# A change to a kernel

A Trainium2 kernel in Tile. Each change is traced through the code before it is run; then its result is given, and at the end why.

## The inputs

From the reference program:

~~~python
kernel_name = 'mk_gps_d1_gnn_r8_0d03de'
~~~

The reference program's inputs, by name, type and shape:

~~~text
x: float32 [6250, 256]
src: int32 [100000]
dst: int32 [100000]
L0_gnn_W1: float32 [256, 256]
L0_gnn_b1: float32 [256]
L0_gnn_W2: float32 [256, 256]
L0_gnn_b2: float32 [256]
L0_mix_kln_weight: float32 [8, 1, 32]
L0_mix_kln_bias: float32 [8, 1, 32]
L0_mix_vln_weight: float32 [8, 1, 32]
L0_mix_vln_bias: float32 [8, 1, 32]
L0_ffn_gate_w: float32 [256, 8]
L0_ffn_gate_b: float32 [8]
L0_ffn_w1: float32 [8, 256, 1024]
L0_ffn_b1: float32 [8, 1024]
L0_ffn_w2: float32 [8, 1024, 256]
L0_ffn_b2: float32 [8, 256]
~~~

## The kernel

This version passes the check below. Parts that the changes do not touch are left out, as marked.

~~~python
from contextlib import ExitStack
import concourse.bass as bass
import concourse.tile as tile
from concourse import mybir
from concourse._compat import with_exitstack
F32 = mybir.dt.float32
BF16 = mybir.dt.bfloat16
F32R = mybir.dt.float32r
I32 = mybir.dt.int32
AF = mybir.ActivationFunctionType
OP = mybir.AluOpType
AX = mybir.AxisListType
ET = mybir.EngineType
P = 128
N = 6250
D = 256
NT = 49
LAST = N - (NT - 1) * P
G = 7
NG = NT // G
DZ = 2 * D
DW = DZ + 2
E_N = 100000
KTOP = 1 << 30
SR, SG = 98, 8
SW = SG * P
REM = E_N - (SR - 1) * SW
PSRC = 54 * P
PAD = 224.0
NB = NT
J0 = 24
JP = J0 // 2
NC = JP + 1
GT = 9
GE = GT * P
NW = NB * NC
BW = 256
NK = (NW + P) // P
NKB = -(-NK * P // NC)
SRT = (SR + 2) * SW
NSC = (E_N + P - 1) // P
AW = D + 2
RW = 2 * D + 2
NOV = (NT + 1) * P
H, HC = 8, 32
NE, F = 8, 1024
FC = F // P
CAP = 977
SLOTS = NE * CAP
CT = (CAP + P - 1) // P
CLAST = CAP - (CT - 1) * P
EPS = 1e-5
NZ = 16
MIX = 0.6
NR = 3
FMAX = 3.4028234663852886e38
def rows(t):
    return P if t < NT - 1 else LAST
@with_exitstack
def gnn_mix_moe_kernel(ctx: ExitStack, tc: tile.TileContext, x, src, dst, w1t, b1g, w2t, b2g,
                       kw, kb, vw, vb, gate_w, gate_b, fw1, fb1, fw2, fb2, out):
    nc = tc.nc
    dram = ctx.enter_context(tc.tile_pool(name="dram", bufs=1, space=bass.MemoryType.DRAM))
    z_d = dram.tile([NT * P, DZ], F32, name="z_d")
    srt_d = dram.tile([SRT], I32, name="srt_d")
    half_d = dram.tile([SR * SW // BW, BW], F32, name="half_d")
    low_d = dram.tile([NKB * NC], I32, name="low_d")
    st_d = dram.tile([64 * NC, 1], I32, name="st_d")
    ovf_d = dram.tile([NOV, AW], F32, name="ovf_d")
    buf_d = dram.tile([SLOTS + NT * P, RW], F32, name="buf_d")
    const = ctx.enter_context(tc.tile_pool(name="const", bufs=1))
    jp = const.tile([P, P], I32, name="jp")
    nc.gpsimd.iota(jp, pattern=[[1, P]], base=0, channel_multiplier=-1)
    ident = const.tile([P, P], F32, name="ident")
    nc.vector.tensor_scalar(ident, jp, 0.0, None, op0=OP.is_equal)
    before = const.tile([P, P], BF16, name="before")
    nc.vector.tensor_scalar(before, jp, 0.0, None, op0=OP.is_gt)
    minus = const.tile([P, P], F32R, name="minus")
    nc.vector.tensor_scalar(minus, ident, -1.0, None, op0=OP.mult)
    ones_b = const.tile([P, P], BF16, name="ones_b")
    nc.vector.memset(ones_b, 1.0)
    ones_f = const.tile([P, P], F32, name="ones_f")
    nc.vector.memset(ones_f, 1.0)
    iot = const.tile([P, 2 * P], I32, name="iot")
    nc.gpsimd.iota(iot, pattern=[[1, 2 * P]], base=0, channel_multiplier=0)
    lane = const.tile([P, P], F32, name="lane")
    nc.vector.tensor_copy(lane, iot[:, :P])
    rev = const.tile([P, NE], F32, name="rev")
    nc.vector.tensor_scalar(rev, iot[:, :NE], -1.0, float(NE), op0=OP.mult, op1=OP.add)
    tok_i = const.tile([P, NT], I32, name="tok_i")
    nc.gpsimd.iota(tok_i, pattern=[[P, NT]], base=SLOTS, channel_multiplier=1)
    tok = const.tile([P, NT], F32, name="tok")
    nc.vector.tensor_copy(tok, tok_i)
    num = const.tile([P, NT], F32, name="num")
    nc.vector.tensor_scalar(num, tok, -float(SLOTS), None, op0=OP.add)
    eps = const.tile([P, 1], F32, name="eps")
    nc.vector.memset(eps, EPS)
    mv1 = const.tile([P, NT, 2], F32, name="mv1")
    rs1 = const.tile([P, NT], F32, name="rs1")
    nm1 = const.tile([P, NT], F32, name="nm1")
    st_r = const.tile([1, NW + 1], I32, name="st_r")
    nscan = const.tile([1, 1], I32, name="nscan")
    gw = const.tile([P, 2, NE], F32, name="gw")
    gb = const.tile([P, NE], F32, name="gb")
    fb1_s = const.tile([P, NE * FC], F32, name="fb1_s")
    wc = const.tile([P, 2, D], F32, name="wc")
    bias = const.tile([P, D], F32, name="bias")
    kwc = const.tile([P, 2], F32, name="kwc")
    kbc = const.tile([P, 2], F32, name="kbc")
    vwr = const.tile([P, D], F32, name="vwr")
    vbr = const.tile([P, D], F32, name="vbr")
    zs_ = ExitStack()
    z_p = zs_.enter_context(tc.tile_pool(name="z", bufs=1))
    z_s = z_p.tile([P, J0, DW], F32R, name="z_s")
    def load_x(t, t0, n):
        full = n if t0 + n < NT else n - 1
        if full < n:
            nc.vector.memset(t[:, n - 1, :], 0.0)
        if full:
            nc.sync.dma_start(t[:, :full, :],
                              x[t0 * P:(t0 + full) * P, :].rearrange("(t p) d -> p t d", p=P))
        if full < n:
            nc.sync.dma_start(t[:LAST, n - 1, :], x[(NT - 1) * P:, :])
    with tc.tile_pool(name="early", bufs=1) as ep, tc.tile_pool(name="work", bufs=2) as wp, \
            tc.tile_pool(name="eps", bufs=1, space=bass.MemoryType.PSUM) as pp:
        s_i = ep.tile([SR, SW], I32, name="s_i")
        d_i = ep.tile([SR, SW], I32, name="d_i")
# ... lines 128 to 132 left out
        w2s = ep.tile([P, 2, D], F32, name="w2s")
# ... lines 134 to 136 left out
        bias2 = ep.tile([P, D], F32, name="bias2")
# ... lines 138 to 145 left out
        nc.scalar.dma_start(fb1_s, fb1)
        zero = ep.tile([P, RW], F32, name="zero")
        nc.gpsimd.memset(zero, 0.0)
        nc.gpsimd.memset(zero[:, RW - 1:], float(NT * P))
        nz = SLOTS // P
        nc.scalar.dma_start(buf_d[:nz * P, :].rearrange("(t p) d -> p t d", p=P),
                            zero[:, None, :].to_broadcast([P, nz, RW]))
        nc.scalar.dma_start(buf_d[nz * P:SLOTS, :], zero[:SLOTS - nz * P, :])
        nc.scalar.dma_start(ovf_d.rearrange("(t p) d -> p t d", p=P),
                            zero[:, None, :AW].to_broadcast([P, NT + 1, AW]))
        padk = ep.tile([2, SW], F32, name="padk")
# ... lines 157 to 159 left out
        kx = ep.tile([SR, SW], F32, name="kx")
        ky = ep.tile([SR, SW], F32, name="ky")
# ... lines 162 to 167 left out
        less_mean = ep.tile([P, P], F32, name="less_mean")
# ... lines 169 to 172 left out
        vu = ep.tile([P, G * 2, P + 1], F32, name="vu")
        nc.gpsimd.memset(vu[:, :, P:], 1.0)
        vh = vu[:, :, :P].rearrange("p k (h e) -> p k h e", e=HC)
        pS = pp.tile([P, 2, P + 2], F32, name="pS")
        xs, us = [], []
        def finish(g, u):
            nc.scalar.activation(vu[:, :, :P], u, AF.Square)
            hs = [P, G * 2, P // HC]
            sd = wp.tile(hs, F32, name="sd")
# ... lines 182 to 190 left out
        def mixer():
            for g in range(NG):
                gs = slice(g * G, (g + 1) * G)
                for n in range(len(xs), min(g + 3, NG)):
                    xs.append(wp.tile([P, G, D], F32, name="xg", bufs=3))
                    load_x(xs[n], n * G, G)
                xg = xs[g]
                st6 = wp.tile([P, G, 6], F32, name="st6")
# ... lines 199 to 206 left out
                u = ep.tile([P, G * 2, P], F32, name="u", bufs=2)
                for t in range(G):
# ... lines 209 to 212 left out
                    zr = z_s[:, tt, :] if tt < J0 else wp.tile([P, DW], F32R, name="zr", bufs=3)
                    xn = wp.tile([P, D], F32, name="xn")
                    nc.scalar.activation(xn, xg[:, t, :], AF.Identity, scale=rs1[:, tt:tt + 1],
                                         bias=nm1[:, tt:tt + 1])
                    pT = pp.tile([P, 2, P], F32, name="pT")
                    for c in range(2):
                        nc.tensor.transpose(pT[:, c, :], xn[:, c * P:(c + 1) * P], ident)
                    xT = wp.tile([P, 2, P], F32, name="xT")
                    nc.scalar.copy(xT, pT)
                    pz = pp.tile([P, D], F32, name="pz", bufs=2)
# ... lines 223 to 228 left out
                    pu = pp.tile([P, 2, P], F32, name="pz", bufs=2)
# ... lines 230 to 238 left out
        def tick():
            nonlocal due
            due += MIX
            while due >= 1:
                due -= 1
                next(pieces, None)
        cur, oth = kx, ky
        HS = SW // 2
        halves = (slice(0, HS), slice(HS, SW))
        def pairs(a, b, j, mirror=False):
            a = a.rearrange("r (m q) -> r m q", q=2 * j)
            b = b.rearrange("r (m q) -> r m q", q=2 * j)
            lo, hi = a[:, :, :j], a[:, :, j:]
            if mirror:
                hi = hi[:, :, ::-1]
            nc.vector.tensor_tensor(b[:, :, :j], lo, hi, op=OP.min)
            nc.vector.tensor_tensor(b[:, :, j:], lo, hi, op=OP.max)
        def step(j, mirror=False):
            nonlocal cur, oth
            pairs(cur, oth, j, mirror)
            cur, oth = oth, cur
            tick()
        def last_steps():
            nonlocal cur, oth
            for hf in halves:
                a, b = cur, oth
                for j in (4, 2, 1):
                    pairs(a[:, hf], b[:, hf], j)
                    a, b = b, a
                tick()
            cur, oth = oth, cur
# ... lines 270 to 274 left out
        def class_starts():
# ... lines 276 to 279 left out
            heads = wp.tile([SR, SR, SW // BW], F32, name="heads", bufs=1)
# ... lines 281 to 283 left out
            pf = pp.tile([P, SG, P], F32, name="pn")
            pf = pf.rearrange("p g r -> p (g r)")[:, :nq]
            nc.tensor.matmul(pf, ones_f[:SR, :], heads.rearrange("r a g -> r (a g)"), start=True, stop=True)
            below = wp.tile([P, NK, nq], BF16, name="below", bufs=1)
            nc.vector.tensor_tensor(below, pf[:, None, :].to_broadcast([P, NK, nq]),
                                    lowk[:, :, None].to_broadcast([P, NK, nq]), op=OP.is_lt)
            blk = wp.tile([P, 2, NK], F32, name="blk", bufs=1)
# ... lines 291 to 293 left out
            bi = wp.tile([P, 2, NK], I32, name="bi", bufs=1)
            nc.vector.tensor_copy(bi[:, 0, :], blk[:, 0, :])
            nc.vector.tensor_scalar(bi[:, 1, :], blk[:, 1, :], float(na), None, op0=OP.add)
            at = wp.tile([P, 2, NK], F32, name="at", bufs=1)
            for h in range(2):
                kb = wp.tile([P, NK, BW], F32, name="kb", bufs=1)
# ... lines 300 to 306 left out
            st_i = wp.tile([P, NK], I32, name="st_i", bufs=1)
# ... lines 308 to 311 left out
            size = wp.tile([1, NB, NC], F32, name="size", bufs=1)
            nc.vector.tensor_tensor(size.rearrange("o b c -> o (b c)"), st_r[:, 1:], st_r[:, :NW], op=OP.subtract)
            nc.vector.tensor_scalar(size[:, :, NC - 1:], size[:, :, NC - 1:], float(P - GE), None, op0=OP.add)
            most = wp.tile([1, 1], F32, name="most", bufs=1)
            nc.vector.tensor_reduce(most, size.rearrange("o b c -> o (b c)"), AX.X, OP.max)
            nc.vector.tensor_scalar(nscan, most, float(P), float(NSC), op0=OP.is_gt, op1=OP.mult)
        low_i = ep.tile([NKB, NC], I32, name="low_i")
        nc.gpsimd.iota(low_i, pattern=[[1, NC]], base=0, channel_multiplier=32)
        nc.vector.tensor_scalar(low_i, low_i, 15, KTOP, op0=OP.logical_shift_left, op1=OP.bitwise_or)
        nc.sync.dma_start(low_d.rearrange("(b c) -> b c", c=NC), low_i)
        lowk = ep.tile([P, NK], F32, name="lowk")
        nc.sync.dma_start(lowk.bitcast(I32), low_d[:NK * P].rearrange("(p k) -> p k", k=NK))
        for q in range(1, 8):
            B = 1 << q
            h = B // 2
            pn = pp.tile([P, SG, P], F32, name="pn")
            pr = pp.tile([P, SG, P], F32, name="pr")
# ... lines 329 to 334 left out
            c, o = (ep.tile([P, SG, SR], F32, name=f"c{i}") for i in range(2))
            low = wp.tile([P, SG, 64], F32, name="low", bufs=1)
# ... lines 337 to 379 left out
            pt = pp.tile([P, SG, P], F32, name="pn")
            lo = wp.tile([SR, SG, P // 2], F32, name="lo", bufs=1)
# ... lines 382 to 400 left out
        for _ in pieces:
            pass
        nc.vector.tensor_add(bias, bias, bias2)
        for c in range(2):
            cs = slice(c * P, (c + 1) * P)
            kwc1, kbc1 = kwc[:, c:c + 1], kbc[:, c:c + 1]
            su = ep.tile([P, P], F32, name="su")
            nc.vector.tensor_scalar(su, ones_f, pS[:, c, P:P + 1], None, op0=OP.mult)
            psr = pp.tile([P, P], F32, name="pz", bufs=2)
            nc.tensor.matmul(psr, su, ident, start=True, stop=True)
            a = ep.tile([P, P], F32, name=f"a{c}")
# ... lines 412 to 414 left out
            k1 = ep.tile([P, 2], F32, name=f"k1{c}")
# ... lines 416 to 424 left out
        for r0, r1 in ((0, 96), (96, SR)):
            nc.sync.dma_start(srt_d[r0 * SW:r1 * SW].rearrange("(r w) -> r w", w=SW), cur.bitcast(I32)[r0:r1])
    def add_rows(ps, lhsT, z, first, last):
        nc.tensor.matmul(ps[:, :AW], lhsT, z[:, D:], start=first, stop=False, skip_group_check=True)
        nc.tensor.matmul(ps[:, :D], lhsT, z[:, :D], start=False, stop=last, skip_group_check=True)
    nit = nc.values_load(nscan[0:1, 0:1], min_val=0, max_val=NSC,
                         skip_runtime_bounds_check_because="zero or NSC by its arithmetic")
    with tc.tile_pool(name="over", bufs=1) as op, \
            tc.tile_pool(name="ops", bufs=1, space=bass.MemoryType.PSUM) as pp:
        own = op.tile([P, 1], I32, name="own")
        nc.gpsimd.iota(own, pattern=[[0, 1]], base=NT * P, channel_multiplier=1)
        ownf = op.tile([P, 1], F32, name="ownf")
        nc.vector.tensor_copy(ownf, own)
        rank = op.tile([P, 1], F32, name="rank")
        nc.vector.tensor_scalar(rank, ownf, -float(NT * P), None, op0=OP.add)
        with tc.For_i(0, nit) as i:
            key = op.tile([P, 1], I32, name="key")
            nc.sync.dma_start(key, srt_d[bass.ds(i * P, P)].rearrange("(p o) -> p o", o=1))
            ngb = op.tile([P, 1], I32, name="ngb")
            nc.vector.tensor_scalar(ngb, key, 7, (1 << 13) - 1, op0=OP.logical_shift_right, op1=OP.bitwise_and)
            bk = op.tile([P, 1], I32, name="bk")
            nc.vector.tensor_scalar(bk, key, 20, 63, op0=OP.logical_shift_right, op1=OP.bitwise_and)
            sr = op.tile([P, 1], I32, name="sr")
            nc.vector.tensor_scalar(sr, key, P - 1, None, op0=OP.bitwise_and)
            nc.vector.scalar_tensor_tensor(sr, bk, float(P), sr, op0=OP.mult, op1=OP.add)
            cl = op.tile([P, 1], I32, name="cl")
            nc.vector.tensor_scalar(cl, ngb, 8, None, op0=OP.logical_shift_right)
            cf = op.tile([P, 1], F32, name="cf")
            nc.vector.tensor_scalar(cf, cl, float(NC - 1), None, op0=OP.min)
            room = op.tile([P, 1], F32, name="room")
# ... lines 455 to 457 left out
            first = op.tile([P, 1], I32, name="first")
# ... lines 459 to 461 left out
            on = op.tile([P, 1], F32, name="on")
            nc.vector.tensor_tensor(on, room, rank, op=OP.is_le)
            real = op.tile([P, 1], F32, name="real")
            nc.vector.tensor_scalar(real, sr, float(NT * P), None, op0=OP.is_lt)
            nc.vector.tensor_mul(on, on, real)
            tf = op.tile([P, 1], F32, name="tf")
# ... lines 468 to 470 left out
            ti = op.tile([P, 1], I32, name="ti")
            nc.vector.tensor_copy(ti, tf)
            wide = op.tile([P, P], F32, name="wide")
            nc.vector.tensor_scalar(wide, ones_f, tf, None, op0=OP.mult)
            pw = pp.tile([P, P], F32, name="pw")
            nc.tensor.transpose(pw, wide, ident)
            eqo = op.tile([P, P], F32R, name="eqo")
            nc.vector.tensor_scalar(eqo, pw, tf, None, op0=OP.is_equal)
            zo = op.tile([P, DW], F32R, name="zo")
# ... lines 480 to 482 left out
            po = pp.tile([P, AW], F32, name="po")
            add_rows(po, eqo, zo, True, True)
            so = op.tile([P, AW], F32, name="so")
# ... lines 486 to 491 left out
    def expert_weights(e):
        wp = wgt[e % 2]
        w1e = wp.tile([P, 2, F], F32, name="w1e")
        nc.scalar.dma_start(w1e, fw1[e].rearrange("(c p) f -> p c f", p=P))
        w2e = wp.tile([P, FC, D], F32, name="w2e")
        nc.scalar.dma_start(w2e, fw2[e].rearrange("(c p) d -> p c d", p=P))
        b2e = wp.tile([P, D], F32, name="b2e")
        nc.scalar.dma_start(b2e, fb2[e:e + 1, :].to_broadcast([P, D]))
        return w1e, w2e, b2e
    with tc.tile_pool(name="gather", bufs=1) as ap_, tc.tile_pool(name="gwork", bufs=2) as wp, \
            tc.tile_pool(name="gps", bufs=1, space=bass.MemoryType.PSUM) as pp:
        tl_ = ExitStack()
        lane_p = pp.tile([P, 2 * P], F32, name="lane_p")
        nc.vector.tensor_copy(lane_p, iot)
        base = ap_.tile([P, NW], I32, name="base")
        nc.gpsimd.iota(base, pattern=[[32, NB], [1, NC]], base=0, channel_multiplier=0)
        nc.vector.tensor_scalar(base, base, 15, KTOP, op0=OP.logical_shift_left, op1=OP.bitwise_or)
# ... lines 509 to 511 left out
        def windows(b):
            n = batch_of[b]
            i = b - batches[n][0]
            if not i:
                keys[n] = (ap_.tile([P, G, GT], I32, name="kg", bufs=2),
                           ap_.tile([G * NC, P], I32, name="kc", bufs=2))
# ... lines 518 to 524 left out
        def decode(n_):
            b0, nb = batches[n_]
            kg, kc = keys.pop(n_)
            idx = ap_.tile([P, G, GT], I32, name="idx", bufs=2)
            nc.vector.tensor_scalar(idx[:, :nb], kg[:, :nb], 7, (1 << 13) - 1, op0=OP.logical_shift_right,
                                    op1=OP.bitwise_and)
            pk = pp.tile([P, G * NC], F32, name="pc", bufs=2)
            n = nb * NC
            nc.tensor.transpose(pk[:, :n], kc.bitcast(F32)[:n], ident[:n, :n])
            ci = ap_.tile([P, G * NC], I32, name="ci", bufs=2)
            nvl = ap_.tile([P, G * NC], F32, name="nvl", bufs=2)
            sll = ap_.tile([P, G * NC], F32, name="sll", bufs=2)
# ... lines 537 to 542 left out
            sn = ap_.tile([P, G, GT], I32, name="sn", bufs=2)
# ... lines 544 to 547 left out
            lf = ap_.tile([P, G, GT], F32, name="lf", bufs=2)
# ... lines 549 to 555 left out
        for i in range(NZ):
            zt = ap_.tile([P, DW], F32R, name=f"zb{i}")
            nc.gpsimd.memset(zt.bitcast(F32)[:, DZ:], 1.0)
            zb.append(zt)
        def one_hots(b):
            idx, lf, nvl, sll = dec.pop(b)
            on = wp.tile([P, JP, 2 * P], BF16, name="on")
            nc.vector.tensor_tensor(on, lane_p[:, None, :].to_broadcast([P, JP, 2 * P]),
                                    nvl.to_broadcast([P, JP, 2 * P]), op=OP.is_equal)
            od = wp.tile([P, JP, P], BF16, name="od")
            nc.vector.tensor_tensor(od, lane_p[:, None, :P].to_broadcast([P, JP, P]),
                                    sll.to_broadcast([P, JP, P]), op=OP.is_equal)
            og = wp.tile([P, GT, P], F32R, name="og")
            nc.vector.tensor_tensor(og, lane_p[:, None, :P].to_broadcast([P, GT, P]),
                                    lf.to_broadcast([P, GT, P]), op=OP.is_equal)
            return idx, on, od, og
        listed, used = [], [0]
        def gathers():
            while listed and listed[0][0] < used[0] + NZ:
                n, i = listed.pop(0)
                nc.gpsimd.indirect_dma_start(
                    out=zb[n % NZ].bitcast(F32)[:, :DZ], out_offset=None, in_=z_d,
                    in_offset=bass.IndirectOffsetOnAxis(ap=i, axis=0))
        def counts(on, od, j0):
            n = min(4, J0 - j0)
            pc = pp.tile([P, 4, P], F32, name="pc", bufs=2)
            for j in range(j0, j0 + n):
                nc.tensor.matmul(pc[:, j - j0, :], on[:, j // 2, (j % 2) * P:(j % 2 + 1) * P],
                                 od[:, j // 2, :], start=True, stop=True, skip_group_check=True)
            cn = wp.tile([P, 4, P], F32R, name="cn", bufs=3)
            nc.scalar.copy(cn[:, :n, :], pc[:, :n, :])
            return cn
        def transposed(x_, name):
            pT = lp.tile([P, 2, P], F32, name="pT")
            for c in range(2):
                nc.tensor.transpose(pT[:, c, :], x_[:, c * P:(c + 1) * P], ident)
            xT = wp.tile([P, 2, P], F32, name=name)
            nc.scalar.copy(xT, pT)
            return xT
        wgt = [ctx.enter_context(tc.tile_pool(name="wgt0", bufs=1, side="right"))]
        ahead = [expert_weights(0)]
        ebase = ap_.tile([P, NT + 1, NE], F32, name="ebase")
        nc.vector.memset(ebase[:, 0, :], 0.0)
        lp = tl_.enter_context(tc.tile_pool(name="lps", bufs=1, space=bass.MemoryType.PSUM))
# ... lines 600 to 602 left out
        def inputs(b):
            k = group_of[b]
            if b == groups[k][0]:
                tokens[k] = (wp.tile([P, G, RW], F32, name="row", bufs=NR),
                             wp.tile([P, G, 6], F32, name="st6"), wp.tile([P, G, 2], F32, name="mv"))
            t = b - groups[k][0]
            load_x(tokens[k][0][:, t:t + 1, D:2 * D], b, 1)
            ovs[b] = wp.tile([P, AW], F32, name="ov", bufs=3)
            nc.sync.dma_start(ovs[b], ovf_d[b * P:(b + 1) * P, :])
        def place(b):
            k = group_of[b]
            return tokens[k], b - groups[k][0]
        def normed(b):
            (row, _, _), t = place(b)
            xn = wp.tile([P, D], F32, name="xn")
            nc.scalar.activation(xn, row[:, t, D:2 * D], AF.Identity, scale=rs1[:, b:b + 1],
                                 bias=nm1[:, b:b + 1])
            xTs[b] = transposed(xn, "xT")
        def projected(b):
            (row, _, _), t = place(b)
            xt = row[:, t, D:2 * D]
            py = lp.tile([P, D], F32, name="py")
            xT = xTs.pop(b)
            for c in range(2):
                nc.tensor.matmul(py, xT[:, c, :], wc[:, c, :], start=(c == 0), stop=(c == 1))
            nc.vector.tensor_add(xt, xt, bias)
            nc.vector.tensor_add(xt, xt, py)
        def meaned(b, pa):
            (row, st6, mv), t = place(b)
            xt = row[:, t, D:2 * D]
            ov = ovs.pop(b)
            nc.vector.tensor_add(ov, ov, pa)
            rc = wp.tile([P, 1], F32, name="rc", bufs=4)
            nc.vector.tensor_scalar(rc, ov[:, D:D + 1], 1.0, None, op0=OP.max)
            nc.vector.reciprocal(rc, rc)
            nc.vector.scalar_tensor_tensor(xt, ov[:, :D], rc, xt, op0=OP.mult, op1=OP.add)
            nc.vector.bn_stats(st6[:, t, :], xt)
            nc.vector.bn_aggr(mv[:, t, :], st6[:, t, :])
        def gate_pieces(k):
# ... lines 642 to 645 left out
            rs = wp.tile([P, G], F32, name="rs")
            nc.scalar.activation(rs[:, :n], mv[:, :n, 1], AF.Sqrt, bias=eps)
            nc.vector.reciprocal(rs[:, :n], rs[:, :n])
            lgr = lp.tile([P, 3, G * NE], F32, name="lgr")
            lgp = lgr[:, 0, :].rearrange("p (t e) -> p t e", e=NE)
            rkp = lgr[:, 1:, :]
# ... lines 652 to 660 left out
            def work(name, dt=F32):
                return wp.tile([P, G, NE], dt, name=name)[:, :n]
            def small(name, dt=F32):
                return wp.tile([P, G], dt, name=name)[:, :n]
# ... lines 665 to 677 left out
            nc.vector.tensor_tensor(lg, lg, mxb, op=OP.subtract)
# ... lines 679 to 694 left out
            nc.vector.tensor_mul(row[:, :n, RW - 2], prb, kept)
            nc.vector.tensor_copy(row[:, :n, RW - 1], num[:, gs])
            first = small("first")
            nc.vector.tensor_scalar(first, sel, -float(CAP), float(NE * CAP), op0=OP.mult, op1=OP.add)
            sl = small("sl")
            nc.vector.scalar_tensor_tensor(sl, pos, float(CAP - 1), first, op0=OP.min, op1=OP.add)
            nc.vector.tensor_sub(sl, sl, tok[:, gs])
            nc.vector.tensor_mul(sl, sl, kept)
            slot_s = small("slot_s", I32)
            nc.vector.tensor_add(slot_s, sl, tok[:, gs])
            yield
            for t in range(n):
                r = rows(g0 + t)
                st = nc.gpsimd.indirect_dma_start(
                    out=buf_d, out_offset=bass.IndirectOffsetOnAxis(ap=slot_s[:r, t:t + 1], axis=0),
                    in_=row[:r, t, :], in_offset=None)
                tc.declare_no_dep(st.ins, group="dispatch", reason="each token has a row of its own")
                tc.add_to_no_dep_group("dispatch", st.ins)
                yield
            full = n if g0 + n < NT else n - 1
# ... lines 715 to 721 left out
        for b in range(-1, NB):
# ... lines 723 to 742 left out
            pa = pp.tile([P, AW], F32, name="pa", bufs=2)
# ... lines 744 to 775 left out
    with tc.tile_pool(name="wgt1", bufs=1) as w1_, tc.tile_pool(name="ffn", bufs=2) as wp, \
            tc.tile_pool(name="fps", bufs=1, space=bass.MemoryType.PSUM) as pp:
        wgt.append(w1_)
        ahead.append(expert_weights(1))
        for e in range(NE):
            w1e, w2e, b2e = ahead.pop(0)
            bt = wp.tile([P, CT, RW], F32, name="bt")
            r0 = e * CAP
            rl = r0 + (CT - 1) * P
            nc.sync.dma_start(bt[:, :CT - 1, :], buf_d[r0:rl, :].rearrange("(t p) d -> p t d", p=P))
            nc.sync.dma_start(bt[:CLAST, CT - 1, :], buf_d[rl:r0 + CAP, :])
            bT = wp.tile([P, 2, CAP], F32, name="bT")
            for t in range(CT):
                n = P if t < CT - 1 else CLAST
                pT = pp.tile([P, 2, P], F32, name="pT", bufs=2)
                for c in range(2):
                    nc.tensor.transpose(pT[:, c, :n], bt[:n, t, c * P:(c + 1) * P], ident[:n, :n])
                nc.vector.tensor_copy(bT[:, :, t * P:t * P + n], pT[:, :, :n])
            hm = wp.tile([P, FC, CAP], F32, name="hm")
            half = (CAP + 1) // 2
            for f in range(FC):
                for c0, c1 in ((0, half), (half, CAP)):
                    pu = pp.tile([P, half], F32, name="pu", bufs=3)
                    for c in range(2):
                        nc.tensor.matmul(pu[:, :c1 - c0], w1e[:, c, f * P:(f + 1) * P], bT[:, c, c0:c1],
                                         start=(c == 0), stop=(c == 1))
                    nc.scalar.activation(hm[:, f, c0:c1], pu[:, :c1 - c0], AF.Relu,
                                         bias=fb1_s[:, e * FC + f:e * FC + f + 1])
            tki = wp.tile([P, CT], I32, name="tki")
            nc.vector.tensor_copy(tki[:, :CT - 1], bt[:, :CT - 1, RW - 1])
            nc.vector.tensor_copy(tki[:CLAST, CT - 1:], bt[:CLAST, CT - 1:, RW - 1])
            for t in range(CT):
                n = P if t < CT - 1 else CLAST
                pd = pp.tile([P, D], F32, name="pd", bufs=2)
                for f in range(FC):
                    nc.tensor.matmul(pd[:n], hm[:, f, t * P:t * P + n], w2e[:, f, :], start=(f == 0),
                                     stop=(f == FC - 1))
                yt = wp.tile([P, D], F32, name="yt", bufs=3)
                nc.vector.tensor_add(yt[:n], pd[:n], b2e[:n])
                nc.vector.tensor_scalar(yt[:n], yt[:n], bt[:n, t, RW - 2:RW - 1], None, op0=OP.mult)
                lim = wp.tile([P, D], F32, name="lim", bufs=3)
                low = wp.tile([P, D], F32, name="low")
                ok = wp.tile([P, D], I32, name="ok")
                nc.vector.tensor_scalar(lim[:n], yt[:n], FMAX, 1e4, op0=OP.is_gt, op1=OP.mult)
                nc.vector.tensor_scalar(low[:n], yt[:n], -FMAX, 1e4, op0=OP.is_lt, op1=OP.mult)
                nc.vector.tensor_sub(lim[:n], lim[:n], low[:n])
                nc.vector.tensor_scalar(ok[:n], yt[:n], 0.0, 0.0, op0=OP.mult, op1=OP.is_equal)
                nc.vector.copy_predicated(lim[:n], ok[:n], yt[:n])
                nc.vector.tensor_add(lim[:n], lim[:n], bt[:n, t, D:2 * D])
                st = nc.gpsimd.indirect_dma_start(
                    out=out, out_offset=bass.IndirectOffsetOnAxis(ap=tki[:n, t:t + 1], axis=0),
                    in_=lim[:n], in_offset=None, bounds_check=N - 1, oob_is_err=False)
                tc.declare_no_dep(st.ins, group="result", reason="each token has one slot")
                tc.add_to_no_dep_group("result", st.ins)
            if e + 2 < NE:
                ahead.append(expert_weights(e + 2))
_IN = [
# ... lines 833 to 841 left out
_LAY = {
# ... lines 843 to 847 left out
def kernel(**inputs):
# ... lines 849 to 853 left out
    for name, given, lay in _IN:
        a = _np.ascontiguousarray(_LAY[lay](_np.asarray(inputs[given])))
        arrays[f"in_{name}_dram"] = a
        args[name] = nc.dram_tensor(f"in_{name}_dram", a.shape, mybir.dt.from_np(a.dtype),
                                    kind="ExternalInput").ap()
    out = nc.dram_tensor("out_dram", (N, D), F32, kind="ExternalOutput").ap()
# ... lines 860 to 864 left out
~~~

## The check

Each version is built for the chip and then run in the instruction-level simulator with its race detector on. The run must end, and the outputs must be finite and agree with the reference within bounds. A version can fail by a data race, a semaphore race, a deadlock, NaN or inf, wrong values, a read of memory that it has not written, or a refusal by the build. The simulator fills memory that was never written with NaN and refuses most reads of bytes that still belong to an earlier tile. Tile gives a tile its slot at its first write; tiles of one tag take their slots in the order in which the code first writes them, while other ready work may be reordered; a deadlock over slots is found when the kernel is built.

## Change 1, to the kernel above

~~~diff
--- before.py
+++ after.py
@@ -40,17 +40,18 @@
 SRT = (SR + 2) * SW
 NSC = (E_N + P - 1) // P
 AW = D + 2
-RW = 2 * D + 2
+RW = 2 * D + 1
 NOV = (NT + 1) * P
 H, HC = 8, 32
 NE, F = 8, 1024
 FC = F // P
 CAP = 977
-SLOTS = NE * CAP
-CT = (CAP + P - 1) // P
-CLAST = CAP - (CT - 1) * P
+ET_ = -(-CAP // P)
+SP_ = ET_ // 2
+NS = 32
+S0 = 24
 EPS = 1e-5
-NZ = 16
+NZ = 13
 MIX = 0.6
 NR = 3
 FMAX = 3.4028234663852886e38
@@ -67,7 +68,7 @@
     low_d = dram.tile([NKB * NC], I32, name="low_d")
     st_d = dram.tile([64 * NC, 1], I32, name="st_d")
     ovf_d = dram.tile([NOV, AW], F32, name="ovf_d")
-    buf_d = dram.tile([SLOTS + NT * P, RW], F32, name="buf_d")
+    buf_d = dram.tile([(NT + 1) * P, RW], F32, name="buf_d")
     const = ctx.enter_context(tc.tile_pool(name="const", bufs=1))
     jp = const.tile([P, P], I32, name="jp")
     nc.gpsimd.iota(jp, pattern=[[1, P]], base=0, channel_multiplier=-1)
@@ -88,11 +89,21 @@
     rev = const.tile([P, NE], F32, name="rev")
     nc.vector.tensor_scalar(rev, iot[:, :NE], -1.0, float(NE), op0=OP.mult, op1=OP.add)
     tok_i = const.tile([P, NT], I32, name="tok_i")
-    nc.gpsimd.iota(tok_i, pattern=[[P, NT]], base=SLOTS, channel_multiplier=1)
-    tok = const.tile([P, NT], F32, name="tok")
-    nc.vector.tensor_copy(tok, tok_i)
-    num = const.tile([P, NT], F32, name="num")
-    nc.vector.tensor_scalar(num, tok, -float(SLOTS), None, op0=OP.add)
+    nc.gpsimd.iota(tok_i, pattern=[[P, NT]], base=0, channel_multiplier=1)
+    none = const.tile([P, NT], F32, name="none")
+    nc.vector.tensor_scalar(none, tok_i, float(N), 1000.0, op0=OP.is_ge, op1=OP.mult)
+    is_tok = const.tile([P, 1], F32, name="is_tok")
+    nc.vector.tensor_scalar(is_tok, none[:, NT - 1:], 0.0, None, op0=OP.is_equal)
+    prow = const.tile([P, 1], F32, name="prow")
+    nc.vector.tensor_copy(prow, tok_i[:, :1])
+    tnum = const.tile([P, NT], F32, name="tnum")
+    nc.vector.tensor_scalar(tnum, iot[:, :NT], 1.0, None, op0=OP.add)
+    cj = const.tile([P, 2], F32, name="cj")
+    for j in range(2):
+        nc.vector.tensor_scalar(cj[:, j:j + 1], prow, -float(j), None, op0=OP.add)
+    idx_s = const.tile([P, 2 * NS], I32, name="idx_s")
+    tki_s = const.tile([P, 2 * NS], I32, name="tki_s")
+    exp_s = const.tile([1, NS + 1], I32, name="exp_s")
     eps = const.tile([P, 1], F32, name="eps")
     nc.vector.memset(eps, EPS)
     mv1 = const.tile([P, NT, 2], F32, name="mv1")
@@ -102,7 +113,6 @@
     nscan = const.tile([1, 1], I32, name="nscan")
     gw = const.tile([P, 2, NE], F32, name="gw")
     gb = const.tile([P, NE], F32, name="gb")
-    fb1_s = const.tile([P, NE * FC], F32, name="fb1_s")
     wc = const.tile([P, 2, D], F32, name="wc")
     bias = const.tile([P, D], F32, name="bias")
     kwc = const.tile([P, 2], F32, name="kwc")
@@ -143,14 +153,10 @@
         nc.scalar.dma_start(vbr, vb[None, :].to_broadcast([P, D]))
         nc.scalar.dma_start(gw, gate_w.rearrange("(c p) e -> p c e", p=P))
         nc.scalar.dma_start(gb, gate_b[None, :].to_broadcast([P, NE]))
-        nc.scalar.dma_start(fb1_s, fb1)
         zero = ep.tile([P, RW], F32, name="zero")
         nc.gpsimd.memset(zero, 0.0)
-        nc.gpsimd.memset(zero[:, RW - 1:], float(NT * P))
-        nz = SLOTS // P
-        nc.scalar.dma_start(buf_d[:nz * P, :].rearrange("(t p) d -> p t d", p=P),
-                            zero[:, None, :].to_broadcast([P, nz, RW]))
-        nc.scalar.dma_start(buf_d[nz * P:SLOTS, :], zero[:SLOTS - nz * P, :])
+        nc.scalar.dma_start(buf_d[:P, :], zero)
+        nc.scalar.dma_start(buf_d[NT * P + LAST:, :], zero[LAST:, :])
         nc.scalar.dma_start(ovf_d.rearrange("(t p) d -> p t d", p=P),
                             zero[:, None, :AW].to_broadcast([P, NT + 1, AW]))
         padk = ep.tile([2, SW], F32, name="padk")
@@ -489,15 +495,16 @@
             nc.gpsimd.indirect_dma_start(out=ovf_d, out_offset=bass.IndirectOffsetOnAxis(ap=ti, axis=0),
                                          in_=so, in_offset=None)
             nc.vector.tensor_scalar(rank, rank, float(P), None, op0=OP.add)
-    def expert_weights(e):
-        wp = wgt[e % 2]
+    def expert_weights(wp, e):
         w1e = wp.tile([P, 2, F], F32, name="w1e")
-        nc.scalar.dma_start(w1e, fw1[e].rearrange("(c p) f -> p c f", p=P))
+        nc.sync.dma_start(w1e, fw1[bass.ds(e, 1)].rearrange("e (c p) f -> p (e c) f", p=P))
         w2e = wp.tile([P, FC, D], F32, name="w2e")
-        nc.scalar.dma_start(w2e, fw2[e].rearrange("(c p) d -> p c d", p=P))
+        nc.sync.dma_start(w2e, fw2[bass.ds(e, 1)].rearrange("e (c p) d -> p (e c) d", p=P))
+        b1e = wp.tile([P, FC], F32, name="b1e")
+        nc.sync.dma_start(b1e, fb1[:, bass.ds(e * FC, FC)])
         b2e = wp.tile([P, D], F32, name="b2e")
-        nc.scalar.dma_start(b2e, fb2[e:e + 1, :].to_broadcast([P, D]))
-        return w1e, w2e, b2e
+        nc.sync.dma_start(b2e, fb2[bass.ds(e, 1), :].to_broadcast([P, D]))
+        return w1e, w2e, b1e, b2e
     with tc.tile_pool(name="gather", bufs=1) as ap_, tc.tile_pool(name="gwork", bufs=2) as wp, \
             tc.tile_pool(name="gps", bufs=1, space=bass.MemoryType.PSUM) as pp:
         tl_ = ExitStack()
@@ -592,14 +599,16 @@
             xT = wp.tile([P, 2, P], F32, name=name)
             nc.scalar.copy(xT, pT)
             return xT
-        wgt = [ctx.enter_context(tc.tile_pool(name="wgt0", bufs=1, side="right"))]
-        ahead = [expert_weights(0)]
-        ebase = ap_.tile([P, NT + 1, NE], F32, name="ebase")
+        weights = {0: expert_weights(ctx.enter_context(tc.tile_pool(name="wgt0", bufs=1, side="right")), 0)}
+        ebase = const.tile([P, NT + 1, NE], F32, name="ebase")
         nc.vector.memset(ebase[:, 0, :], 0.0)
         lp = tl_.enter_context(tc.tile_pool(name="lps", bufs=1, space=bass.MemoryType.PSUM))
         groups = [(g * G, G) for g in range(NG - 1)] + [(NT - 7, 4), (NT - 3, 3)]
         group_of = [k for k, (_, n) in enumerate(groups) for _ in range(n)]
         tokens, ovs, xTs, gate = {}, {}, {}, {}
+        LG = 3 * G * NE
+        places = const.tile([P, 2 * NE * ET_], F32, name="places")
+        nc.vector.memset(places, 0.0)
         def inputs(b):
             k = group_of[b]
             if b == groups[k][0]:
@@ -646,9 +655,9 @@
             rs = wp.tile([P, G], F32, name="rs")
             nc.scalar.activation(rs[:, :n], mv[:, :n, 1], AF.Sqrt, bias=eps)
             nc.vector.reciprocal(rs[:, :n], rs[:, :n])
-            lgr = lp.tile([P, 3, G * NE], F32, name="lgr")
-            lgp = lgr[:, 0, :].rearrange("p (t e) -> p t e", e=NE)
-            rkp = lgr[:, 1:, :]
+            lgr = lp.tile([P, LG + 2 * NE * ET_], F32, name="lgr")
+            lgp = lgr[:, :G * NE].rearrange("p (t e) -> p t e", e=NE)
+            rkp = lgr[:, G * NE:LG].rearrange("p (i c) -> p i c", i=2)
             for t in range(n):
                 nc.vector.tensor_scalar(hn[:, t, :], row[:, t, D:2 * D], mv[:, t, 0:1], rs[:, t:t + 1],
                                         op0=OP.subtract, op1=OP.mult)
@@ -675,6 +684,8 @@
             oh = work("ohe", BF16)
             nc.vector.tensor_tensor(oh, rev[:, None, :].to_broadcast(shape),
                                     sel[:, :, None].to_broadcast(shape), op=OP.is_equal)
+            if g0 + n == NT:
+                nc.vector.tensor_scalar(oh[:, n - 1, :], oh[:, n - 1, :], is_tok, None, op0=OP.mult)
             nc.vector.tensor_tensor(lg, lg, mxb, op=OP.subtract)
             nc.scalar.activation(lg, lg, AF.Exp)
             prb = small("prb")
@@ -692,26 +703,42 @@
             nc.vector.tensor_reduce(pos, pv, AX.X, OP.add)
             kept = small("kept")
             nc.vector.tensor_scalar(kept, pos, float(CAP), None, op0=OP.is_lt)
-            nc.vector.tensor_mul(row[:, :n, RW - 2], prb, kept)
-            nc.vector.tensor_copy(row[:, :n, RW - 1], num[:, gs])
-            first = small("first")
-            nc.vector.tensor_scalar(first, sel, -float(CAP), float(NE * CAP), op0=OP.mult, op1=OP.add)
-            sl = small("sl")
-            nc.vector.scalar_tensor_tensor(sl, pos, float(CAP - 1), first, op0=OP.min, op1=OP.add)
-            nc.vector.tensor_sub(sl, sl, tok[:, gs])
-            nc.vector.tensor_mul(sl, sl, kept)
-            slot_s = small("slot_s", I32)
-            nc.vector.tensor_add(slot_s, sl, tok[:, gs])
+            nc.vector.tensor_mul(row[:, :n, RW - 1], prb, kept)
+            hi = small("hi")
+            nc.vector.tensor_scalar(hi, pos, float(CAP), 1000.0, op0=OP.is_ge, op1=OP.mult)
+            nc.vector.tensor_add(hi, hi, none[:, gs])
+            nc.vector.scalar_tensor_tensor(hi, sel, -float(ET_), hi, op0=OP.mult, op1=OP.add)
+            pi = small("pi", I32)
+            nc.vector.tensor_copy(pi, pos)
+            qi = small("qi", I32)
+            nc.vector.tensor_scalar(qi, pi, 7, None, op0=OP.logical_shift_right)
+            qf = small("qf")
+            nc.vector.tensor_copy(qf, qi)
+            nc.vector.scalar_tensor_tensor(hi, qf, float(NE * ET_), hi, op0=OP.add, op1=OP.add)
+            nc.vector.tensor_scalar(pi, pi, P - 1, None, op0=OP.bitwise_and)
+            lo = small("lo")
+            nc.vector.tensor_copy(lo, pi)
+            full = n if g0 + n < NT else n - 1
+            r0 = (g0 + 1) * P
+            nc.sync.dma_start(buf_d[r0:r0 + full * P, :].rearrange("(t p) d -> p t d", p=P), row[:, :full, :])
+            if full < n:
+                nc.sync.dma_start(buf_d[NT * P:NT * P + LAST, :], row[:LAST, n - 1, :])
             yield
+            pa_ = wp.tile([P, G, P], BF16, name="pa_", bufs=1)[:, :n]
+            nc.vector.tensor_tensor(pa_, lane_p[:, None, :P].to_broadcast([P, n, P]),
+                                    lo[:, :, None].to_broadcast([P, n, P]), op=OP.is_equal)
+            nt = NE * ET_
+            pe_ = wp.tile([P, G, nt], BF16, name="pe_", bufs=1)[:, :n]
+            nc.vector.tensor_tensor(pe_, lane_p[:, None, :nt].to_broadcast([P, n, nt]),
+                                    hi[:, :, None].to_broadcast([P, n, nt]), op=OP.is_equal)
+            pb_ = wp.tile([P, G, 2, nt], BF16, name="pb_", bufs=1)[:, :n]
+            nc.vector.tensor_scalar(pb_[:, :, 0, :], pe_, prow, None, op0=OP.mult)
+            nc.vector.tensor_tensor(pb_[:, :, 1, :], pe_, tnum[:, gs, None].to_broadcast([P, n, nt]), op=OP.mult)
             for t in range(n):
-                r = rows(g0 + t)
-                st = nc.gpsimd.indirect_dma_start(
-                    out=buf_d, out_offset=bass.IndirectOffsetOnAxis(ap=slot_s[:r, t:t + 1], axis=0),
-                    in_=row[:r, t, :], in_offset=None)
-                tc.declare_no_dep(st.ins, group="dispatch", reason="each token has a row of its own")
-                tc.add_to_no_dep_group("dispatch", st.ins)
-                yield
-            full = n if g0 + n < NT else n - 1
+                nc.tensor.matmul(lgr[:, LG:], pa_[:, t, :], pb_[:, t].rearrange("p a c -> p (a c)"), start=(t == 0),
+                                 stop=(t == n - 1), skip_group_check=True)
+            nc.vector.tensor_add(places, places, lgr[:, LG:])
+            yield
             nc.sync.dma_start(out[g0 * P:(g0 + full) * P, :].rearrange("(t p) d -> p t d", p=P),
                               row[:, :full, D:2 * D])
             if full < n:
@@ -773,62 +800,125 @@
                 pass
         tl_.close()
     zs_.close()
-    with tc.tile_pool(name="wgt1", bufs=1) as w1_, tc.tile_pool(name="ffn", bufs=2) as wp, \
-            tc.tile_pool(name="fps", bufs=1, space=bass.MemoryType.PSUM) as pp:
-        wgt.append(w1_)
-        ahead.append(expert_weights(1))
-        for e in range(NE):
-            w1e, w2e, b2e = ahead.pop(0)
-            bt = wp.tile([P, CT, RW], F32, name="bt")
-            r0 = e * CAP
-            rl = r0 + (CT - 1) * P
-            nc.sync.dma_start(bt[:, :CT - 1, :], buf_d[r0:rl, :].rearrange("(t p) d -> p t d", p=P))
-            nc.sync.dma_start(bt[:CLAST, CT - 1, :], buf_d[rl:r0 + CAP, :])
-            bT = wp.tile([P, 2, CAP], F32, name="bT")
-            for t in range(CT):
-                n = P if t < CT - 1 else CLAST
-                pT = pp.tile([P, 2, P], F32, name="pT", bufs=2)
+    with tc.tile_pool(name="table", bufs=1) as tp, tc.tile_pool(name="wgt", bufs=3) as wgt, \
+            tc.tile_pool(name="ffn", bufs=2) as wp, tc.tile_pool(name="fps", bufs=1, space=bass.MemoryType.PSUM) as pp:
+        def row_of(name, n=NE):
+            return tp.tile([P, n], F32, name=name)
+        cnt, cum = row_of("cnt"), row_of("cum")
+        nc.vector.tensor_scalar(cnt, ebase[:, NT, :], float(CAP), float(2 * P - 1), op0=OP.min, op1=OP.add)
+        cni = tp.tile([P, NE], I32, name="cni")
+        nc.vector.tensor_copy(cni, cnt)
+        nc.vector.tensor_scalar(cni, cni, 8, None, op0=OP.logical_shift_right)
+        nc.vector.tensor_copy(cum, cni)
+        nc.vector.tensor_scalar(cum[:, :1], cum[:, :1], 1.0, None, op0=OP.max)
+        for e in range(1, NE):
+            nc.vector.tensor_add(cum[:, e:e + 1], cum[:, e:e + 1], cum[:, e - 1:e])
+        gone = tp.tile([P, NS, NE], F32, name="gone")
+        nc.vector.tensor_tensor(gone, cum[:, None, :].to_broadcast([P, NS, NE]),
+                                lane[:, :NS, None].to_broadcast([P, NS, NE]), op=OP.is_le)
+        exp_f, beg, col = row_of("exp_f", NS), row_of("beg", NS), row_of("col", NS)
+        nc.vector.tensor_reduce(exp_f, gone, AX.X, OP.add)
+        nc.vector.tensor_mul(gone, gone, cum[:, None, :].to_broadcast([P, NS, NE]))
+        nc.vector.tensor_reduce(beg, gone, AX.X, OP.max)
+        nc.vector.tensor_sub(beg, lane[:, :NS], beg)
+        nc.vector.scalar_tensor_tensor(col, exp_f, float(SP_), beg, op0=OP.mult, op1=OP.add)
+        nc.vector.tensor_scalar(col, col, 2.0, None, op0=OP.mult)
+        nc.vector.tensor_scalar(exp_s[:, :NS], exp_f[:1, :], float(NE - 1), None, op0=OP.min)
+        nc.vector.tensor_copy(exp_s[:, NS:], cum[:1, NE - 1:])
+        nt = NE * ET_
+        pick = tp.tile([P, NS, 2], F32, name="pick")
+        nc.vector.tensor_tensor(pick[:nt], col[:nt, :, None].to_broadcast([nt, NS, 2]),
+                                cj[:nt, None, :].to_broadcast([nt, NS, 2]), op=OP.is_equal)
+        plc = tp.tile([P, nt], F32, name="plc")
+        nc.vector.scalar_tensor_tensor(plc, places[:, nt:], float(P), places[:, :nt], op0=OP.mult, op1=OP.add)
+        pT = pp.tile([P, 2, P], F32, name="pT")
+        nc.tensor.transpose(pT[:nt, 0, :], plc, ident)
+        plT = tp.tile([P, P], F32, name="plT")
+        nc.vector.tensor_copy(plT[:nt], pT[:nt, 0, :])
+        nc.tensor.matmul(pT[:, 1, :2 * NS], plT[:nt], pick[:nt].rearrange("p s j -> p (s j)"), start=True, stop=True)
+        nc.vector.tensor_copy(idx_s, pT[:, 1, :2 * NS])
+        nc.vector.tensor_scalar(plT[:, :2 * NS], pT[:, 1, :2 * NS], float(P), float(NT * P), op0=OP.is_lt,
+                                op1=OP.mult)
+        nc.vector.scalar_tensor_tensor(plT[:, :2 * NS], pT[:, 1, :2 * NS], -float(P), plT[:, :2 * NS], op0=OP.add,
+                                       op1=OP.add)
+        nc.vector.tensor_copy(tki_s, plT[:, :2 * NS])
+        bts, bTs, hms, experts = {}, {}, {}, {}
+        def fetch(s, n=4):
+            if s not in experts:
+                _, es = nc.values_load_multi_w_load_instructions(
+                    exp_s[0:1, s:s + n], engines=[ET.SP], min_val=0, max_val=NE - 1,
+                    skip_runtime_bounds_check_because="the number of an expert")
+                experts.update({s + i: e for i, e in enumerate(es)})
+            if s:
+                weights[s] = expert_weights(wgt, experts[s])
+            bts[s] = wp.tile([P, 2, RW], F32, name="bt", bufs=4)
+            for j in range(2):
+                nc.gpsimd.indirect_dma_start(
+                    out=bts[s][:, j, :], out_offset=None, in_=buf_d,
+                    in_offset=bass.IndirectOffsetOnAxis(ap=idx_s[:, 2 * s + j:2 * s + j + 1], axis=0))
+        def turned(s):
+            pT = pp.tile([P, 2, 2, P], F32, name="pB", bufs=2)
+            for j in range(2):
                 for c in range(2):
-                    nc.tensor.transpose(pT[:, c, :n], bt[:n, t, c * P:(c + 1) * P], ident[:n, :n])
-                nc.vector.tensor_copy(bT[:, :, t * P:t * P + n], pT[:, :, :n])
-            hm = wp.tile([P, FC, CAP], F32, name="hm")
-            half = (CAP + 1) // 2
+                    nc.tensor.transpose(pT[:, c, j, :], bts[s][:, j, c * P:(c + 1) * P], ident)
+            bTs[s] = wp.tile([P, 2, 2 * P], F32, name="bT")
+            nc.vector.tensor_copy(bTs[s], pT.rearrange("p c j q -> p c (j q)"))
+        def up(s):
+            w1e, _, b1e, _ = weights[s]
+            hms[s] = wp.tile([P, FC, 2 * P], F32, name="hm")
+            bT = bTs.pop(s)
             for f in range(FC):
-                for c0, c1 in ((0, half), (half, CAP)):
-                    pu = pp.tile([P, half], F32, name="pu", bufs=3)
-                    for c in range(2):
-                        nc.tensor.matmul(pu[:, :c1 - c0], w1e[:, c, f * P:(f + 1) * P], bT[:, c, c0:c1],
-                                         start=(c == 0), stop=(c == 1))
-                    nc.scalar.activation(hm[:, f, c0:c1], pu[:, :c1 - c0], AF.Relu,
-                                         bias=fb1_s[:, e * FC + f:e * FC + f + 1])
-            tki = wp.tile([P, CT], I32, name="tki")
-            nc.vector.tensor_copy(tki[:, :CT - 1], bt[:, :CT - 1, RW - 1])
-            nc.vector.tensor_copy(tki[:CLAST, CT - 1:], bt[:CLAST, CT - 1:, RW - 1])
-            for t in range(CT):
-                n = P if t < CT - 1 else CLAST
+                pu = pp.tile([P, 2 * P], F32, name="pu", bufs=3)
+                for c in range(2):
+                    nc.tensor.matmul(pu, w1e[:, c, f * P:(f + 1) * P], bT[:, c, :], start=(c == 0), stop=(c == 1))
+                nc.scalar.activation(hms[s][:, f, :], pu, AF.Relu, bias=b1e[:, f:f + 1])
+        def down(s):
+            _, w2e, _, b2e = weights.pop(s)
+            hm, bt = hms.pop(s), bts.pop(s)
+            for j in range(2):
                 pd = pp.tile([P, D], F32, name="pd", bufs=2)
                 for f in range(FC):
-                    nc.tensor.matmul(pd[:n], hm[:, f, t * P:t * P + n], w2e[:, f, :], start=(f == 0),
-                                     stop=(f == FC - 1))
+                    nc.tensor.matmul(pd, hm[:, f, j * P:(j + 1) * P], w2e[:, f, :], start=(f == 0), stop=(f == FC - 1))
                 yt = wp.tile([P, D], F32, name="yt", bufs=3)
-                nc.vector.tensor_add(yt[:n], pd[:n], b2e[:n])
-                nc.vector.tensor_scalar(yt[:n], yt[:n], bt[:n, t, RW - 2:RW - 1], None, op0=OP.mult)
+                nc.vector.tensor_add(yt, pd, b2e)
+                nc.vector.tensor_scalar(yt, yt, bt[:, j, RW - 1:RW], None, op0=OP.mult)
                 lim = wp.tile([P, D], F32, name="lim", bufs=3)
                 low = wp.tile([P, D], F32, name="low")
                 ok = wp.tile([P, D], I32, name="ok")
-                nc.vector.tensor_scalar(lim[:n], yt[:n], FMAX, 1e4, op0=OP.is_gt, op1=OP.mult)
-                nc.vector.tensor_scalar(low[:n], yt[:n], -FMAX, 1e4, op0=OP.is_lt, op1=OP.mult)
-                nc.vector.tensor_sub(lim[:n], lim[:n], low[:n])
-                nc.vector.tensor_scalar(ok[:n], yt[:n], 0.0, 0.0, op0=OP.mult, op1=OP.is_equal)
-                nc.vector.copy_predicated(lim[:n], ok[:n], yt[:n])
-                nc.vector.tensor_add(lim[:n], lim[:n], bt[:n, t, D:2 * D])
+                nc.vector.tensor_scalar(lim, yt, FMAX, 1e4, op0=OP.is_gt, op1=OP.mult)
+                nc.vector.tensor_scalar(low, yt, -FMAX, 1e4, op0=OP.is_lt, op1=OP.mult)
+                nc.vector.tensor_sub(lim, lim, low)
+                nc.vector.tensor_scalar(ok, yt, 0.0, 0.0, op0=OP.mult, op1=OP.is_equal)
+                nc.vector.copy_predicated(lim, ok, yt)
+                nc.vector.tensor_add(lim, lim, bt[:, j, D:2 * D])
                 st = nc.gpsimd.indirect_dma_start(
-                    out=out, out_offset=bass.IndirectOffsetOnAxis(ap=tki[:n, t:t + 1], axis=0),
-                    in_=lim[:n], in_offset=None, bounds_check=N - 1, oob_is_err=False)
-                tc.declare_no_dep(st.ins, group="result", reason="each token has one slot")
+                    out=out, out_offset=bass.IndirectOffsetOnAxis(ap=tki_s[:, 2 * s + j:2 * s + j + 1], axis=0),
+                    in_=lim, in_offset=None, bounds_check=N - 1, oob_is_err=False)
+                tc.declare_no_dep(st.ins, group="result", reason="each token has one place")
                 tc.add_to_no_dep_group("result", st.ins)
-            if e + 2 < NE:
-                ahead.append(expert_weights(e + 2))
+        for s in range(3):
+            fetch(s)
+        turned(0)
+        up(0)
+        for s in range(S0):
+            if s + 3 < S0:
+                fetch(s + 3)
+            if s + 1 < S0:
+                turned(s + 1)
+                up(s + 1)
+            down(s)
+        used_s = nc.values_load(exp_s[0:1, NS:], min_val=1, max_val=NS,
+                                skip_runtime_bounds_check_because="the number of pairs")
+        def rest(s, n):
+            with tc.If(used_s > s):
+                for i in range(s, s + n):
+                    fetch(i, n)
+                    turned(i)
+                    up(i)
+                    down(i)
+                if s + n < NS:
+                    rest(s + n, 2 if n < 4 and s + n + 2 < NS - 2 else NS - s - n)
+        rest(S0, 2)
 _IN = [
     ("x", "x", None), ("src", "src", None), ("dst", "dst", None),
     ("w1t", "L0_gnn_W1", "T"), ("b1g", "L0_gnn_b1", None),
~~~

### Trace

1. Hunks, in order.
- Constants: `RW` 514→513, `SLOTS/CT/CLAST` go, `ET_`=8, `SP_`=4, `NS`=32, `S0`=24, `NZ` 16→13.
- `buf_d` becomes [6400, 513].
- Const tiles `none`, `is_tok`, `prow`, `tnum`, `cj`, `idx_s`, `tki_s`, `exp_s`; `tok`, `num` and `fb1_s` go.
- Zero fill of `buf_d`: rows 0..127 and `NT*P+LAST` onward.
- `expert_weights(wp, e)`: dynamic expert slices on SP, new tile `b1e`.
- `ebase` moves to const; `places` [P,128] is new.
- `lgr` is now [P,296] in PSUM.
- Padding tokens are masked in `oh`.
- `gate_pieces`: rows are stored in token order and a matmul builds `places`, replacing the scatter and the "dispatch" group.
- The FFN walks 32 pairs of 128-row chunks, 24 of them static and the rest under nested `If`. New tags are `pB`, `bt` (bufs 4), `bT`, `hm`, and the weight tags (bufs 3).

2. Coverage of `buf_d`. LAST = 6250-6144 = 106. The zero writes cover rows 0..127 and 6378..6399. Group 0 writes 128..1023. The last group has g0=46, n=3, full=2 and writes rows 6016..6271, then `buf_d[NT*P:NT*P + LAST, :]` writes 6272..6377. No row is left unwritten. Token 128t+p sits at row 128(t+1)+p. The gate value goes to column `RW - 1` = 512 and is read as `bt[:, j, RW-1:RW]`, so the columns agree.

3. Is `hi` the right column? `sel` is NE-e. `hi` = -8(8-e) + (q+64) = 8e+q, plus 1000 for pos>=977 or a padding token. For e=0, q=0 it is 0; for e=7, pos=976 it is 56+7=63. `lane_p[:, None, :nt]` spans 0..63, so dropped tokens match nothing. Both one-hots take one PSUM operand (`lane_p`) and one SBUF operand, within VectorE's limit.

4. Exactness in bf16: `prow` is at most 127 and `tnum` at most 49, both exact. Each output (lo, column) receives one token, because positions within an expert are distinct. `lgr[:, LG:]` occupies columns 168..295, 1184 bytes in all, within a bank. Its `start=(t == 0)` clears the bits of the whole bank, and the Trainium skill's PSUM page says data stays. The printed order puts this after the rank result has been read into `pos`, so no open group is harmed there. The scheduling of the generator itself is left out.

5. Padding counts. `is_tok` is 1 where 6144+p<6250. For g0=46, n=3, `oh[:, n - 1, :]` is tile 48. That makes `ebase[:, NT, :]` a count of real tokens; the lines that add to it are left out.

6. Pair table. For count 781: 781+255=1036, >>8 gives 4. For 977: 1232>>8=4. Eight experts give at most 32 = NS. `cum[:, :1]` is at least 1, so pair 0 belongs to expert 0, which matches `weights = {0: ...}`. For s=4 with cum0=4: `exp_f`=1, `beg`=0, col=2*4=8, which is expert 1's first column. Past the end `exp_f`=8 and col>=64, so `pick` is zero there; the expert load is clamped to 7 by `OP.min`. `cj` = p-j, so pick selects row col+j. Correct.

7. Index values. `plc` = (t+1)*128+p for an occupied place, else 0 since `places` starts at zero. After the transpose and the pick matmul, `idx_s` is the `buf_d` row; an empty place reads row 0, which is zeros. So the gather is fine and in bounds (max 6377).

8. Which row of `out` does an empty place target? `plT = (v < 128) * float(NT * P)`, then `(v + -float(P)) + plT`. Occupied, v=6272 (token 6144): 6144. Occupied, v=128: 0. Empty, v=0: 0-128+6272 = 6144. The bound is `bounds_check=N - 1` = 6249, so 6144 is in bounds. The deleted code stamped empty places with `float(NT * P)` = 6272, which the bound discards; here the subtraction of P moves the sentinel back into the valid range. This suspicion does not close.

9. What is written there? The `bt` row is zero, so `yt` = (pd+b2e)*0 = 0 and `lim` = 0+0 = 0. `out[6144]` receives 256 zeros, where the reference has the residual stream plus the expert's term. Are there always empty places? Real capacity is 8*977 at most, while every visited pair holds 256: four pairs hold 1024>977, so each full expert leaves at least 47 places empty; for count 781, 243 places are empty. Expert 7's last pair nearly always has empty places.

10. Could token 6144's own scatter land last? It is in one chunk only. Empty places of later experts, and of later chunks, write after it in issue order. Within one DMA a repeated index keeps just one writer's data, by the Trainium skill's DMA rules. The group `"result"` also declares these writes independent, while they now share row 6144, so between neighbouring scatters nothing orders them. A final real value would need luck.

11. Is this a race by the detector's measure first? The group exempts these scatters from dependencies in both versions, and the passing version carries the same declaration. If the detector compares actual rows despite it, B would come first; the printed lines do not settle that.

12. FFN slots. At s=1, `fetch(4)` needs a fourth `w2e` slot while tiles 1, 2, 3 are live. Does it cycle? `w1e` of 1 was last read in `up(1)` at s=0. `w2e` of 1 is freed by `down(1)`, whose operands (`hm` 1, `bt` 1, `b2e` 1) were all fetched before `fetch(4)`. Only the SP load waits; no cycle. `bt`: 1..4 live with bufs=4. Inside the `If` branches each pair runs alone: 24-25, 26-27, then 28-31 since 30<30 is false.

13. PSUM in the FFN: `pT` 1, `pB` 2, `pu` 3, `pd` 2 = 8 banks, exactly full. `transpose(pT[:nt, 0, :], plc, ident)` and the pick matmul share one bank but run in a dependent chain. SBUF: about 53 KiB for `wgt`, 16 for `bt`, 16 for `hm`, far from the limit. In the gather phase `NZ` frees 6168 bytes against about 5 KiB of new tiles.

14. Dynamic slices: `fw1[bass.ds(e, 1)].rearrange("e (c p) f -> p (e c) f")` merges a size-1 dimension and is regular. The experts' registers are on SP, the engine that issues those loads. `tki_s` and `idx_s` are written for all 64 columns before use.

15. Weighing. Certain on every schedule: many zero rows are scattered to valid row 6144 alongside its real result. The numbers stay finite, and the forecast is one wrong output row. The second possibility is the detector objecting to those unordered writes. The remaining risk is a tolerance loose enough to let one row of 6250 through.

Verdict before the run: it gives wrong values (chance of passing: 12 in 100).

### Result

The version failed with a data race.

~~~text
RaceCondition: Single-core race (core 0)
WRITE(out_dram) without proper synchronization with prior op WRITE(out_dram) that updates DMASW7_49 to 944, but this WRITE only waited on DMASW7_49 >= 928. Both are SDMA packets (numbered per (queue, engine) ring, over the whole run, in the order their producers registered them): prior is packets on SWDGE queue 0 (qPoolDynamic) engines 6,7,8,9,10,11,12,13,14,15 (#467 on engine 0); current is packets on SWDGE queue 0 (qPoolDynamic) engines 0,1,2,3,4,5,6,7,8,9,10,11,12,13,14,15 (#468 on engine 0): the two DMAs spray these bytes over their engines differently (or the simulator does not know which [cut]
Prior Instruction I-13999 :  PL DMACopy wait:S[DVE_49]>=1732 out=[dt.float32@out_dram_set:[[256, 6250], [1, 256]]] in=[dt.float32@lim_13988_set:[[256, 128], [1, 256]], dt.int32@tki_s_99_set+4:[[64, 128], [1, 1]], R[Pool_val_6249_13997]] queue=qPoolDynamic mode=Copy oob_is_err=False cce_op=AluOpType.bypass single_packet=False ant_dge_precooked=False  update:S[DMASW7_49]+=16
Current Instruction I-14023 :  PL DMACopy wait:S[DVE_49]>=1741 out=[dt.float32@out_dram_set:[[256, 6250], [1, 256]]] in=[dt.float32@lim_14012_set:[[256, 128], [1, 256]], dt.int32@tki_s_99_set+5:[[64, 128], [1, 1]], R[Pool_val_6249_14021]] queue=qPoolDynamic mode=Copy oob_is_err=False cce_op=AluOpType.bypass single_packet=False ant_dge_precooked=False  update:S[DMASW0_49]+=16
~~~

## Trying a fix

Step 8 found it: empty places target valid row 6144. The current WRITE (`tki_s` column 5) waited for `DMASW7_49` at 928, not the prior's 944 (column 4); step 10's group leaves both unordered. The message is cut. The sentinel must exceed 6249 after subtracting `P`.

~~~diff
--- before.py
+++ after.py
@@ -838,5 +838,5 @@
         nc.tensor.matmul(pT[:, 1, :2 * NS], plT[:nt], pick[:nt].rearrange("p s j -> p (s j)"), start=True, stop=True)
         nc.vector.tensor_copy(idx_s, pT[:, 1, :2 * NS])
-        nc.vector.tensor_scalar(plT[:, :2 * NS], pT[:, 1, :2 * NS], float(P), float(NT * P), op0=OP.is_lt,
+        nc.vector.tensor_scalar(plT[:, :2 * NS], pT[:, 1, :2 * NS], float(P), float((NT + 1) * P), op0=OP.is_lt,
                                 op1=OP.mult)
         nc.vector.scalar_tensor_tensor(plT[:, :2 * NS], pT[:, 1, :2 * NS], -float(P), plT[:, :2 * NS], op0=OP.add,
~~~

An empty place now becomes 0 - 128 + 6400 = 6272, above the bound of 6249, so its write is dropped. Occupied places keep rows 0 to 6249, each once, so the `"result"` group's claim holds again. No tile, count or space total changes. What remains is a fault that the early stop hid, in the later pairs, the nested `If` blocks or the left-out lines that accumulate the counts. That risk looks small. Chance of passing: 87 in 100.

The patched version passed the check.

The run confirms that dropping the writes of empty places removes the race and that the values agree; the patched version was not run on a chip. The patch cures the fault: each valid row of `out` now has at most one scatter writing it (a token over `CAP` has none), so the `"result"` declaration is true. It adds no wait and gives up no part of the change. Another place to mend is the `tki_s` copy: empty places could be given their out-of-range number just before it.

## Why change 1 failed

`declare_no_dep(... "each token has one place")` removes an ordering and is sound while the scatters share no row. Before the change the stamp `float(NT * P)` reached the scatter unaltered, beyond the bound, and each token had at most one of the slots that the scatters read. The Trainium skill's DMA page says that two DMAs are not ordered, even on one queue. A chip would be harmed: zeros contend with the real row, and issue order alone does not decide which write stays.

The trace in hindsight. Steps 8 to 10 found the cause, including "nothing orders them". The error is in the weighing of steps 11 and 15. Step 11 set the race aside with "the passing version carries the same declaration" and held that the printed lines did not settle it. That declaration was true in the kernel before the change and is false here. A declaration to Tile removes dependencies and adds no wait, and the check states that the race detector is on.

Step 15 then ranked wrong values first, although these are only compared once the run ends, while the unordered writes are met during it. Step 10's own finding should have decided for a data race.

Step 13's "about 53 KiB for `wgt`" is off: (8192 + 8192 + 32 + 1024) * 3 = 52320 bytes, about 51 KiB. Step 1 calls `bt`, `bT` and `hm` new tags, but the kernel before the change has tiles of those names; their shapes and the `bufs` of `bt` are what change. Neither slip changes the verdict.

To carry over. When a scatter exempted by `declare_no_dep` gets a new index computation, evaluate the sentinel for empty places through the last operation on it and compare it with `bounds_check`. If it lands on a valid row, several exempted DMAs can share that row, and the unordered writes are met before any comparison of values.
